# A change to a kernel

A Trainium2 kernel in raw Bass. Each change is traced through the code before it is run; then its result is given, and at the end why.

## The inputs

The reference program's inputs, by name, type and shape:

~~~text
x: float32 [16, 512, 128]
adj: float32 [16, 512, 512]
nodemask: float32 [16, 512]
L0_gnn_weight: float32 [5, 128, 128]
L0_gnn_w_ih: float32 [384, 128]
L0_gnn_w_hh: float32 [384, 128]
L0_gnn_b_ih: float32 [384]
L0_gnn_b_hh: float32 [384]
L0_ffn_gate_w: float32 [128, 16]
L0_ffn_gate_b: float32 [16]
L0_ffn_w1: float32 [16, 128, 256]
L0_ffn_b1: float32 [16, 256]
L0_ffn_w2: float32 [16, 256, 128]
L0_ffn_b2: float32 [16, 128]
L0_ffn_gamma: float32 [128]
L0_ffn_beta: float32 [128]
~~~

## The kernel

This version passes the check below. Parts that the changes do not touch are left out, as marked.

~~~python
import concourse.bass as bass
from concourse import mybir
from contextlib import ExitStack
FP32 = mybir.dt.float32
FP32R = mybir.dt.float32r
BF16 = mybir.dt.bfloat16
I32 = mybir.dt.int32
U32 = mybir.dt.uint32
ALU = mybir.AluOpType
ACT = mybir.ActivationFunctionType
AX = mybir.AxisListType
EPS = 1e-5
P = 128
def build(nc, x, adj, nodemask, weight, w_ih, w_hh, b_ih, b_hh, gate_w, gate_b, w1, b1, w2, b2, gamma, beta, out):
    B, N, D = x.shape
    L = weight.shape[0]
    E, _, F = w1.shape
    K = 2
    C = N // P
    FC = F // P
    T = B * N
    S = 2
    G = B // S
    ST = S * L
    ROW = D + 2
    REGION = T + P
# ... lines 27 to 32 left out
    LOADS = 8
    dispatched = nc.dram_tensor("dispatched", [E * REGION + P, ROW], FP32, kind="Internal").ap()
    result = nc.dram_tensor("result", [K * T, D], FP32, kind="Internal").ap()
    ctx = ExitStack()
    with ctx:
        def sb(name, shape, dt=FP32):
            return ctx.enter_context(nc.sbuf_tensor(name, shape, dt))
        def sem(name):
            return ctx.enter_context(nc.semaphore(name))
        ident = sb("ident", [P, P])
        lower = sb("lower", [P, P], BF16)
        ones = sb("ones", [P, P], BF16)
# ... lines 45 to 47 left out
        pad = sb("pad", [P, ROW])
# ... lines 49 to 51 left out
        w_fused_hi = sb("w_fused_hi", [P, L, 3 * D], FP32R)
        w_fused_lo = sb("w_fused_lo", [P, L, 3 * D], FP32R)
        w_hh_hi = sb("w_hh_hi", [P, 3 * D], FP32R)
        w_hh_lo = sb("w_hh_lo", [P, 3 * D], FP32R)
        gate_w_sb = sb("gate_w_sb", [P, E])
# ... lines 57 to 59 left out
        w1_hi = sb("w1_hi", [P, E * F], FP32R)
        w1_lo = sb("w1_lo", [P, E * F], FP32R)
        w2_hi = sb("w2_hi", [P, E * FC * D], FP32R)
        w2_lo = sb("w2_lo", [P, E * FC * D], FP32R)
        x1 = sb("x1", [P, B * C, D])
        norm2_all = sb("norm2_all", [P, B * C, 2])
        base_e = sb("base_e", [P, E])
        adj_raw = [sb(f"adj_raw{s}", [P, C, N]) for s in range(S)]
        edges_all = sb("edges_all", [P, S * C * N], FP32R)
        edges = [edges_all[:, s * C * N:(s + 1) * C * N].rearrange("p (c n) -> p c n", c=C) for s in range(S)]
        h = [sb(f"h{s}", [P, N]) for s in range(S)]
        halves = sb("halves", [P, S, 4, N], FP32R)
        h_hi, h_lo = ([halves[:, s, i, :] for s in range(S)] for i in (0, 1))
        ht_hi, ht_lo = ([halves[:, s, i, :].rearrange("p (c d) -> p c d", c=C) for s in range(S)] for i in (2, 3))
        agg_hi = sb("agg_hi", [P, N], FP32R)
        agg_lo = sb("agg_lo", [P, N], FP32R)
# ... lines 76 to 81 left out
        held = sb("held", [P, 1])
        held_pool = sb("held_pool", [P, 1])
        stat1 = sb("stat1", [P, C, 6])
        norm1 = [sb(f"norm1{s}", [P, C, 2]) for s in range(S)]
        norm2 = [sb(f"norm2{s}", [P, C, 2]) for s in range(S)]
        stat2 = sb("stat2", [P, C, 6])
        payload = [sb(f"payload{s}", [P, C, K, ROW]) for s in range(S)]
        xfT = sb("xfT", [P, N])
        logits = sb("logits", [P, C, E])
        top = sb("top", [P, C, 8])
        top_at = sb("top_at", [P, C, 8], U32)
        chosen = sb("chosen", [P, C, K])
        onehot = sb("onehot", [P, C, K, E])
        both = sb("both", [P, C * E], BF16)
        margin = sb("margin", [P, C, K])
        place = sb("place", [P, C, E])
        picked = sb("picked", [P, C, K, E])
        slots_f = sb("slots_f", [P, C, K])
        slots = [sb(f"slots{s}", [P, C * K], U32) for s in range(S)]
        region_e = sb("region_e", [P, E])
# ... lines 102 to 112 left out
        clipped = sb("clipped", [P, 2, 2])
        tile_map = d_sb[0:1, 0:4 * P].bitcast(I32)
        pad_rows = sb("pad_rows", [1, E], I32)
        bias_raw = sb("bias_raw", [E, F + D])
        bias_hi = sb("bias_hi", [E, F + D], FP32R)
# ... lines 118 to 136 left out
        weight_raw = adj_raw[1][:, 0:2, :].rearrange("p c n -> p (c n)")[:, 0:L * D].rearrange("p (l e) -> p l e", l=L)
        w_ih_raw = h[0][:, 0:3 * D].rearrange("p (g e) -> p g e", g=3)
        w_hh_raw = h[1][:, 0:3 * D].rearrange("p (g e) -> p g e", g=3)
        weightT = adj_raw[1][:, 2:4, :].rearrange("p c n -> p (c n)")[:, 0:L * D].rearrange("p (l e) -> p l e", l=L)
        w_ihT = d_sb[:, 0:3 * D]
        raw = [payload[0][:, :, :, :].rearrange("p c k r -> p (c k r)")[:, 0:1024],
# ... lines 143 to 148 stand in the diff
        loaded_consts = sem("loaded_consts")
        loaded_x0 = sem("loaded_x0")
# ... lines 151 to 157 stand in the diff
        w_transposed = sem("w_transposed")
        w_copied = sem("w_copied")
# ... lines 160 to 163 left out
        edges_ready = [sem(f"edges_ready{s}") for s in range(S)]
        agg_done, r_done, in_done, z_done, t_done = (sem(f"{n}_done") for n in ("agg", "r", "in", "z", "t"))
        r_ready, z_ready, n_ready = (sem(f"{n}_ready") for n in "rzn")
        rh_done, pre_n_ready, d_ready, zd_ready, h_ready = (sem(n) for n in ("rh_done", "pre_n_ready", "d_ready", "zd_ready", "h_ready"))
        agg_hi_ready, agg_lo_ready = sem("agg_hi_ready"), sem("agg_lo_ready")
        h_hi_ready, h_lo_ready = sem("h_hi_ready"), sem("h_lo_ready")
        ht_hi_ready, ht_lo_ready = sem("ht_hi_ready"), sem("ht_lo_ready")
        stat1_ready, aggr1_ready, norm1_ready, rstd1_ready, xn_ready = (sem(n) for n in ("stat1_ready", "aggr1_ready", "norm1_ready", "rstd1_ready", "xn_ready"))
        prep_t_done, h_copied = sem("prep_t_done"), sem("h_copied")
        power1_ready, power2_ready, power3_ready = (sem(f"power{i}_ready") for i in (1, 2, 3))
        x1_ready, stat2_ready, aggr2_ready, norm2_ready, rstd2_ready = (sem(n) for n in ("x1_ready", "stat2_ready", "aggr2_ready", "norm2_ready", "rstd2_ready"))
        payload_ready, post_t_done, xfT_ready, logits_done = (sem(n) for n in ("payload_ready", "post_t_done", "xfT_ready", "logits_done"))
        gate_weight_ready, both_ready, prefix_done, route = (sem(n) for n in ("gate_weight_ready", "both_ready", "prefix_done", "route"))
        slots_ready = sem("slots_ready")
        row_sent = [sem(f"row_sent{s}") for s in range(S)]
        stored = sem("stored")
        loaded_bias = sem("loaded_bias")
        bias_split_hi, bias_split = sem("bias_split_hi"), sem("bias_split")
        bias_zeroed, bias_placed = sem("bias_zeroed"), sem("bias_placed")
        mapping, mapped, map_done, map_ready = sem("mapping"), sem("mapped"), sem("map_done"), sem("map_ready")
        padded = sem("padded")
# ... lines 185 to 193 left out
        x_beta_ready, yn_ready, scaled_ready, final_ready = (sem(n) for n in ("x_beta_ready", "yn_ready", "scaled_ready", "final_ready"))
        final_stored = [sem(f"final_stored{q}") for q in range(RING)]
# ... lines 196 to 218 stand in the diff
            with eng.Fori(1, G - 1) as g:
                for k in range(ST):
                    step(g, k, False, False)
            for k in range(ST):
                step(G - 1, k, False, True)
        def pairs(eng, unit):
            for p in range(-2, SLOTS):
                unit(p, p)
            with eng.Fori(1, PAIRS // SLOTS - 1) as i:
                for u in range(SLOTS):
                    unit(i * SLOTS + u, SLOTS + u)
            for p in range(PAIRS - SLOTS, PAIRS + 2):
                unit(p, p)
# ... lines 232 to 242 stand in the diff
                unit(b, b)
            with eng.Fori(0, turns) as i:
                for q in range(RING):
# ... lines 246 to 251 stand in the diff
            sp.dma_start(w_ih_raw, w_ih.rearrange("(g f) e -> f g e", f=D)).then_inc(loaded_weights, 16)
            sp.dma_start(w_hh_raw, w_hh.rearrange("(g f) e -> f g e", f=D)).then_inc(loaded_weights, 16)
# ... lines 254 to 257 left out
            sp.dma_start(x1[:, 0:S * C, :], x_rows[:, 0:S * C, :]).then_inc(loaded_x0, 16)
            sp.dma_start(adj_raw[0][:, :, :], adj[0].rearrange("(c p) j -> p c j", p=P)).then_inc(loaded_adj[0], 16)
            sp.wait_ge(w_fused, L)
            sp.dma_start(adj_raw[1][:, :, :], adj[1].rearrange("(c p) j -> p c j", p=P)).then_inc(loaded_adj[1], 16)
            sp.dma_start(x1[:, S * C:, :], x_rows[:, S * C:, :]).then_inc(loaded_x, 16)
            sp.dma_start(gate_w_sb[:, :], gate_w).then_inc(loaded_consts, 16)
            sp.dma_start(bias_raw[:, 0:F], b1).then_inc(loaded_bias, 16)
            sp.dma_start(bias_raw[:, F:F + D], b2).then_inc(loaded_bias, 16)
            sp.wait_ge(consts_set, CONSTS)
            sp.dma_start(dispatched[E * REGION:E * REGION + P, :], pad[:, :]).then_inc(padded, 16)
            for dst, src in ((gate_b_sb, gate_b), (gamma_sb, gamma), (beta_sb, beta)):
                sp.dma_start(dst[:, :], src.rearrange("(a n) -> a n", a=1).to_broadcast([P, src.shape[0]])).then_inc(loaded_consts, 16)
            for i in range(2, LOADS):
                src = w_piece(i)
                sp.wait_ge(experts_split, i - 1)
                sp.dma_start(raw[i % 2][:, :].rearrange("p (a b) -> p a b", a=src.shape[1]), src).then_inc(loaded_raw[i % 2], 16)
            with sp.Fori(1, G) as g:
                for s in range(S):
                    sp.wait_ge(edges_ready[s], g)
                    sp.dma_start(adj_raw[s][:, :, :], adj[bass.ds(g * S + s, 1), :, :].rearrange("b (c p) j -> p (b c) j", p=P)).then_inc(loaded_adj[s], 16)
            sp.wait_ge(bias_zeroed, 2)
            for part, row in ((bias_hi[:, :].bitcast(FP32), 0), (bias_lo[:, :], 32)):
# ... lines 280 to 288 stand in the diff
                for u in range(SLOTS):
                    if reused:
                        sp.wait_ge(res_sent[u], i * 2 * 16)
                    for j, row in enumerate(tile_values(sp, i * (2 * SLOTS) + (2 * u + 2 * P), 2, E * REGION)):
                        sp.dma_start(slot[u][:, j, :], dispatched[bass.ds(row, P), :]).then_inc(slot_loaded[u], 16)
# ... lines 294 to 314 left out
        def _(pool):
# ... lines 316 to 343 left out
            def low_part(s, i):
                pool.wait_ge(h_hi_ready, i + 1)
                pool.tensor_tensor(h_lo[s], h[s][:, :], h_hi[s].bitcast(FP32), ALU.subtract).then_inc(h_lo_ready, 1)
            def rstd1_of(g, s):
                rstd_of(post_index(g, s), norm1_ready, norm1[s], power1_ready, rstd1_ready)
            def rstd2_of(g, s):
                rstd_of(post_index(g, s), norm2_ready, norm2[s], power2_ready, rstd2_ready)
            def send_rows(g, s, half):
                i = post_index(g, s)
                pool.wait_ge(consts_set, 4)
                pool.wait_ge(slots_ready, i + 1)
                pool.wait_ge(gate_weight_ready, i + 1)
                for c in range(half * C // 2, (half + 1) * C // 2):
                    for k in range(K):
                        pool.indirect_dma_start(
# ... lines 359 to 395 stand in the diff
                pool.wait_ge(row_sent[s], G * C * K * 16)
            pool.sem_inc(all_sent, 1)
            def hold(n, static):
                if static:
                    pool.wait_ge(pool_held, n)
                pool.tensor_tensor(held_pool[:, :], exponent[:, 0:1], exponent[:, 0:1], ALU.add).then_inc(pool_held, 1)
# ... lines 402 to 427 left out
        def _(pe):
            def mm3(ps, w_hi, w_lo, v_hi, v_lo, start, stop):
                pe.matmul(ps, lhsT=w_hi, rhs=v_lo, start=start, stop=False)
                pe.matmul(ps, lhsT=w_lo, rhs=v_hi, start=False, stop=False)
                return pe.matmul(ps, lhsT=w_hi, rhs=v_hi, start=False, stop=stop)
            R, Z, NN = (slice(i * D, (i + 1) * D) for i in range(3))
# ... lines 434 to 449 left out
            def aggregate(st, g, s):
                pe.wait_ge(ht_lo_ready, st + 1)
                pe.wait_ge(agg_lo_ready, st)
                for c in range(C):
                    pe.matmul(ps_agg[:, :], lhsT=ht_lo[s][:, c, :], rhs=edges[s][:, c, :], start=(c == 0), stop=False)
                    last = pe.matmul(ps_agg[:, :], lhsT=ht_hi[s][:, c, :], rhs=edges[s][:, c, :], start=False, stop=(c == C - 1))
                last.then_inc(agg_done, 1)
            def hidden_gates(st, s):
                pe.wait_ge(h_lo_ready, st + 1)
                pe.wait_ge(rh_done, st)
                mm3(ps_hn[:, :], w_hh_hi[:, NN], w_hh_lo[:, NN], h_hi[s], h_lo[s], True, True)
# ... lines 461 to 472 stand in the diff
                    last = pe.transpose(ps_prep[:, c * P:(c + 1) * P], xn[s][:, c, :], ident[:, :])
                last.then_inc(prep_t_done, 1)
# ... lines 475 to 503 stand in the diff
                    elif k + 1 < S:
# ... lines 505 to 530 stand in the diff
                transpose_prepared(0, s)
            pe.wait_ge(edges_ready[0], 1)
# ... lines 533 to 541 stand in the diff
                for j in range(2):
                    last = pe.matmul(ps_post[0:1, (i * 2 + j) * P:(i * 2 + j + 1) * P], lhsT=clipped[:, i, j:j + 1], rhs=ident[:, :], start=True, stop=True)
            last.then_inc(map_done, 1)
            pe.wait_ge(map_ready, 2)
            pe.wait_ge(bias_placed, 4 * 16)
            pe.wait_ge(experts_split, LOADS)
            def experts_of(p):
                return tile_values(pe, p * 2, 2, E - 1)
            def unit(p, static):
# ... lines 551 to 554 left out
                if up:
# ... lines 556 to 558 left out
                    for j in range(2):
                        o = ps_up[q][:, j * F:(j + 1) * F]
                        hi, lo = (xs[q][:, j * P:(j + 1) * P] for xs in (xs_hi, xs_lo))
# ... lines 562 to 599 left out
        def _(act):
            def copy(o, i):
                return act.activation(o, i, ACT.Copy)
# ... lines 603 to 611 left out
            def prepared(g, s, i):
                act.wait_ge(xn_ready, post_index(g, s) + 1)
                copy(ht_hi[s], xn[s][:, :, :]).then_inc(ht_hi_ready, 1)
                act.wait_ge(prep_t_done, post_index(g, s) + 1)
                copy(h[s][:, :], ps_prep[:, :]).then_inc(h_copied, 1)
                copy(h_hi[s], ps_prep[:, :]).then_inc(h_hi_ready, 1)
            def split_agg(st):
                act.wait_ge(agg_done, st + 1)
                copy(agg_hi[:, :], ps_agg[:, :]).then_inc(agg_hi_ready, 1)
            def normalised(out_of, x, norm):
                for c in range(C):
                    last = act.activation(out_of(c), x(c), ACT.Identity, bias=norm[:, c, 0:1], scale=norm[:, c, 1:2])
                return last
            def prep_norm(g, s):
                i = post_index(g, s)
                act.wait_ge(rstd1_ready, i + 1)
                normalised(lambda c: xn[s][:, c, :], lambda c: x1[:, bass.ds(i * C + c, 1), :], norm1[s]).then_inc(xn_ready, 1)
# ... lines 629 to 644 stand in the diff
                act.activation(payload[s][:, :, :, D], margin[:, :, :], ACT.Sigmoid).then_inc(gate_weight_ready, 1)
            def step(g, k, first, last):
                st = g * ST + k
                s = k % S
# ... lines 649 to 654 stand in the diff
                act.wait_ge(pre_n_ready, st + 1)
                for i in range(2):
                    half = slice(i * N // 2, (i + 1) * N // 2)
# ... lines 658 to 679 stand in the diff
                prep_norm(0, s)
            for s in range(S):
                prepared(0, s, s)
            split_agg(0)
# ... lines 684 to 691 stand in the diff
                    act.wait_ge(up_done, p + 1)
                    if static >= 2:
                        act.wait_ge(hid_t_done, p - 1)
                    act.activation(hid[q], ps_up[q][:, :].rearrange("p (j f) -> p j f", j=2), ACT.Relu).then_inc(hid_ready, 1)
                if 0 <= static - 1 < PAIRS:
# ... lines 697 to 700 left out
                    copy(hid_hi[r], ps_hid[r][:, :]).then_inc(hid_hi_ready, 1)
                if 0 <= static + 2 < PAIRS:
                    act.wait_ge(xs_t_done, p + 3)
                    copy(xs_hi[q], ps_xs[q][:, 0:2 * P]).then_inc(xs_hi_ready, 1)
# ... lines 705 to 723 left out
        def _(dve):
# ... lines 725 to 728 left out
            v.tensor_copy(w_ihT, ps_in[:, 0:3 * D]).then_inc(w_copied, 1)
            v.tensor_copy(weightT[:, 0:4, :].rearrange("p l e -> p (l e)"), ps_r[:, :]).then_inc(w_copied, 1)
            v.tensor_copy(weightT[:, 4, :], ps_z[:, 0:D]).then_inc(w_copied, 1)
            v.wait_ge(bias_ready, 1)
            v.tensor_tensor(bias_rz[:, :], cols[:, 0:2], cols[:, 3:5], ALU.add).then_inc(w_copied, 1)
            v.wait_ge(w_hi_ready, 1)
            v.tensor_tensor(w_hh_lo[:, :], ps_hn[:, 0:3 * D], w_hh_hi[:, :].bitcast(FP32), ALU.subtract).then_inc(w_lo_ready, 1)
            fused_bank = [ps_t, ps_prep, ps_post, ps_r, ps_z]
# ... lines 737 to 746 stand in the diff
                    last = v.bn_aggr(norm[:, c, :], stat[:, c, :])
                last.then_inc(aggr_ready, 1)
                v.wait_ge(aggr_ready, i + 1)
# ... lines 750 to 759 stand in the diff
            def split_agg(st):
                v.wait_ge(agg_hi_ready, st + 1)
                v.tensor_tensor(agg_lo[:, :], ps_agg[:, :], agg_hi[:, :].bitcast(FP32), ALU.subtract).then_inc(agg_lo_ready, 1)
            def post_x1(g, s):
                i = post_index(g, s)
                v.wait_ge(t_done, g * ST + ST - S + s + 1)
                for c in range(C):
                    b = i * C + c
# ... lines 768 to 779 stand in the diff
                v.tensor_copy(payload[s][:, :, :, D + 1].bitcast(I32), dest[:, bass.ds(i * C, C), :])
# ... lines 781 to 787 stand in the diff
                    v.wait_ge(route, i * ROUTE_STEPS + done[0])
                    if then_max:
# ... lines 790 to 800 stand in the diff
                        last = v.max_index(top_at[:, c, :], top[:, c, :], logits[:, c, :])
                    chain(last)
                    chain(v.tensor_copy(chosen[:, :, :], top_at[:, :, 0:K]))
# ... lines 804 to 865 stand in the diff
            v.wait_ge(loaded_x, 16)
# ... lines 867 to 877 stand in the diff
                ins.then_inc(mapping, 1)
                v.wait_ge(mapping, steps[0])
            v.wait_ge(slots_ready, B)
            v.tensor_copy(pad_rows[:, :], base_e[0:1, :]).then_inc(map_ready, 1)
            chain(v.tensor_tensor(count_f[:, :], base_e[:, :], region_e[:, :], ALU.subtract))
            chain(v.tensor_scalar(count_i[:, :], count_f[:, :], float(P - 1), None, ALU.add))
            chain(v.tensor_scalar(count_i[:, :], count_i[:, :], 7, None, ALU.arith_shift_right))
# ... lines 885 to 960 left out
~~~

## The check

Each version is built for the chip and then run in the instruction-level simulator with its race detector on. The run must end, and the outputs must be finite and agree with the reference within bounds. A version can fail by a data race, a semaphore race, a deadlock, NaN or inf, wrong values, a read of memory that it has not written, or a refusal by the build. The simulator fills memory that was never written with NaN and refuses most reads of bytes that still belong to an earlier tile.

## Change 1, to the kernel above

~~~diff
--- before.py
+++ after.py
@@ -143,6 +143,7 @@
                payload[1][:, :, :, :].rearrange("p c k r -> p (c k r)")[:, 0:1024]]
         bank = [ctx.enter_context(nc.psum_tensor(f"bank{i}", [P, 512], FP32)) for i in range(8)]
         ps_agg, ps_r, ps_z, ps_in, ps_hn, ps_t, ps_prep, ps_post = bank
+        post_bank = [ps_post, ps_prep]
         ps_up, ps_hid, ps_down, ps_xs = bank[0:2], bank[2:4], bank[4:6], bank[6:8]
         loaded_weights = sem("loaded_weights")
         loaded_rows = sem("loaded_rows")
@@ -151,7 +152,7 @@
         loaded_x = sem("loaded_x")
         loaded_adj = [sem(f"loaded_adj{s}") for s in range(S)]
         loaded_raw = [sem(f"loaded_raw{s}") for s in range(2)]
-        raw_used = sem("raw_used")
+        expert_hi_ready = sem("expert_hi_ready")
         experts_split = sem("experts_split")
         consts_set = sem("consts_set")
         ident_ready = sem("ident_ready")
@@ -196,23 +197,41 @@
         def post_index(g, s):
             return g * S + s
         block = ctx.enter_context(nc.Block())
-        PREP_STAT = {2: 0, 5: 1}
-        PREP_NORM = {3: 0, 6: 1}
-        POST_STAT = {0: 0, 1: 1}
-        POST_NORM = {0: 0, 2: 1}
-        POST_T = {1: 0, 4: 1}
-        POST_GATE = {2: 0, 5: 1}
-        POST_TOP = {3: 0, 6: 1}
-        POST_COUNT = {3: 0, 6: 1}
-        POST_PLACE = {4: 0, 7: 1}
-        SEND = {4: (0, 0), 5: (0, 1), 7: (1, 0), 8: (1, 1)}
+        VECTOR_WORK = {
+            (0, "a"): ["x1"], (0, "b"): ["post_stats 0"],
+            (1, "a"): ["post_moments 0"], (1, "b"): ["post_stats 1"],
+            (2, "a"): ["post_moments 1", "prep_stats 0"], (2, "b"): ["prep_moments 0"],
+            (3, "a"): ["logits 0"], (3, "b"): ["chosen 0"],
+            (4, "a"): ["places 0"], (4, "b"): ["slots 0"],
+            (5, "a"): ["logits 1"], (5, "b"): ["chosen 1"],
+            (6, "a"): ["places 1"], (6, "b"): ["slots 1"],
+            (7, "a"): ["prep_stats 1"], (7, "b"): ["prep_moments 1"],
+            (8, "a"): ["edges 0"], (8, "b"): ["edges 1"],
+            (9, "a"): ["edges 2"], (9, "b"): ["edges 3", "x1"]}
+        POST_RSTD, PREP_RSTD = {1: 0, 2: 1}, {2: 0, 7: 1}
+        POST_NORM, PREP_NORM = {1: 0, 2: 1}, {3: 0, 8: 1}
+        POST_T, POST_GATE, POST_COUNT = {2: 0, 3: 1}, {3: 0, 4: 1}, {4: 0, 6: 1}
+        POST_COPY, POST_WEIGHT = {2: 0, 3: 1}, {4: 0, 6: 1}
+        SEND = {4: (0, 0), 5: (0, 1), 6: (1, 0), 7: (1, 1)}
+        assert S == 2 and ST == 10
         CONSTS = 15
-        TOP_STEPS, ROUTE_STEPS = 5, 9
+        ROUTE_STARTS = (0, 2, 5, 8)
+        ROUTE_STEPS = 9
         def w_piece(i):
             half = i % (LOADS // 2)
             if i < LOADS // 2:
                 return w1.rearrange("e h f -> h e f")[:, half * 4:half * 4 + 4, :]
             return w2.rearrange("e (c p) d -> p (e c) d", p=P)[:, half * 8:half * 8 + 8, :]
+        def before(g, k, first, last):
+            if k == 0 and first:
+                return None
+            return g * ST + (k - 1), (k - 1) % S, (g if k else g - 1), (k - 1) % ST >= ST - S, not (last and k > 0)
+        def expert_piece(i):
+            hi, lo = (w1_hi, w1_lo) if i < LOADS // 2 else (w2_hi, w2_lo)
+            return hi, lo, slice(i % (LOADS // 2) * 1024, (i % (LOADS // 2) + 1) * 1024)
+        def expert_hi(i):
+            hi, _, part = expert_piece(i)
+            return hi[:, part]
         def groups(eng, step):
             for k in range(ST):
                 step(0, k, True, False)
@@ -232,11 +251,13 @@
         def loads_until(p, static):
             u = static % SLOTS
             return (p - u) * (2 * 16 // SLOTS) + 2 * 16
+        def map_values(eng, values, most):
+            _, loaded = nc.values_load_multi_w_load_instructions(
+                values, engines=[eng.engine], min_val=0, max_val=most, bass_reorder=False,
+                skip_runtime_bounds_check_because="sums of counts from 0 on that the shapes bound, or clipped to these bounds on the chip")
+            return loaded
         def tile_values(eng, at, n, most):
-            _, values = nc.values_load_multi_w_load_instructions(
-                tile_map[0:1, bass.ds(at, n)], engines=[eng.engine], min_val=0, max_val=most, bass_reorder=False,
-                skip_runtime_bounds_check_because="the map is a sum of counts from 0 on, clipped to these bounds on the chip")
-            return values
+            return map_values(eng, tile_map[0:1, bass.ds(at, n)], most)
         def batches(eng, unit):
             first, turns = RING + 1, (B - 3 - (RING + 1)) // RING
             for b in range(-3, first):
@@ -246,6 +267,10 @@
                     unit(i * RING + (first + q), first + q)
             for b in range(first + turns * RING, B + 2):
                 unit(b, b)
+        def pad_regions(eng, half):
+            for e in range(half * E // 2, (half + 1) * E // 2, 2):
+                for row in map_values(eng, pad_rows[0:1, e:e + 2], E * REGION - P):
+                    eng.dma_start(dispatched[bass.ds(row, P), :], pad[:, :]).then_inc(padded, 16)
         @block.sync
         def _(sp):
             sp.dma_start(weight_raw, weight.rearrange("l d e -> d l e")).then_inc(loaded_weights, 16)
@@ -280,9 +305,7 @@
                 for parts, at, width in ((b1_parts, 0, F), (b2_parts, F, D)):
                     sp.dma_start(parts[row:row + 1, :].bitcast(FP32).rearrange("o (e f) -> o e f", e=E), part[:, at:at + width]).then_inc(bias_placed, 16)
             sp.wait_ge(map_ready, 2)
-            for e in range(E):
-                row = sp.value_load(pad_rows[0:1, e:e + 1], min_val=e * REGION, max_val=e * REGION + T)
-                sp.dma_start(dispatched[bass.ds(row, P), :], pad[:, :]).then_inc(padded, 16)
+            pad_regions(sp, 0)
             sp.wait_ge(padded, (E + 1) * 16)
             sp.wait_ge(all_sent, 1)
             def load_slots(i, reused):
@@ -359,37 +382,44 @@
                             out=dispatched[:, :],
                             out_offset=bass.IndirectOffsetOnAxis(ap=slots[s][:, c * K + k:c * K + k + 1], axis=0),
                             in_=payload[s][:, c, k, :], in_offset=None).then_inc(row_sent[s], 16)
+            def split_lo(i):
+                _, lo, part = expert_piece(i)
+                pool.wait_ge(expert_hi_ready, i + 1)
+                pool.tensor_tensor(lo[:, part], raw[i % 2], expert_hi(i).bitcast(FP32), ALU.subtract).then_inc(experts_split, 1)
             def step(g, k, first, last):
-                if not first and k in POST_STAT:
-                    rstd2_of(g - 1, POST_STAT[k])
-                if not last and k in PREP_STAT:
-                    rstd1_of(g + 1, PREP_STAT[k])
+                if not first and k in POST_RSTD:
+                    rstd2_of(g - 1, POST_RSTD[k])
+                if not last and k in PREP_RSTD:
+                    rstd1_of(g + 1, PREP_RSTD[k])
+                if not last and not first and k == ST - 1:
+                    sent(g)
                 if not (last and k >= ST - S):
                     low_part(k % S, g * ST + k + S)
                 if not first and k in SEND:
                     send_rows(g - 1, *SEND[k])
+                if first and k < LOADS:
+                    split_lo(k)
+                if first and k == LOADS:
+                    pool.wait_ge(loaded_bias, 32)
+                    pool.tensor_copy(bias_hi[:, :], bias_raw[:, :]).then_inc(bias_split_hi, 1)
+                    pool.wait_ge(bias_split_hi, 1)
+                    pool.tensor_tensor(bias_raw[:, :], bias_raw[:, :], bias_hi[:, :].bitcast(FP32), ALU.subtract).then_inc(bias_split, 1)
+            def sent(g):
+                for s in range(S):
+                    pool.wait_ge(row_sent[s], g * C * K * 16)
             for s in range(S):
                 rstd1_of(0, s)
             for s in range(S):
                 low_part(s, s)
-            for i in range(LOADS):
-                pool.wait_ge(loaded_raw[i % 2], (i // 2 + 1) * 16)
-                hi, lo = ((w1_hi, w1_lo) if i < LOADS // 2 else (w2_hi, w2_lo))
-                part = slice(i % (LOADS // 2) * 1024, (i % (LOADS // 2) + 1) * 1024)
-                pool.tensor_copy(hi[:, part], raw[i % 2]).then_inc(raw_used, 1)
-                pool.wait_ge(raw_used, i + 1)
-                pool.tensor_tensor(lo[:, part], raw[i % 2], hi[:, part].bitcast(FP32), ALU.subtract).then_inc(experts_split, 1)
-            pool.wait_ge(loaded_bias, 32)
-            pool.tensor_copy(bias_hi[:, :], bias_raw[:, :]).then_inc(bias_split_hi, 1)
-            pool.wait_ge(bias_split_hi, 1)
-            pool.tensor_tensor(bias_raw[:, :], bias_raw[:, :], bias_hi[:, :].bitcast(FP32), ALU.subtract).then_inc(bias_split, 1)
             groups(pool, step)
             pool.wait_ge(z_done, G * ST)
             pool.wait_ge(bias_split, 1)
             pool.memset(b1_parts[:, :].bitcast(FP32), 0.0).then_inc(bias_zeroed, 1)
+            sent(G - 1)
+            for s in range(S):
+                rstd2_of(G - 1, s)
             pool.memset(b2_parts.bitcast(FP32), 0.0).then_inc(bias_zeroed, 1)
             for s in range(S):
-                rstd2_of(G - 1, s)
                 for half in range(2):
                     send_rows(G - 1, s, half)
             for s in range(S):
@@ -461,12 +491,13 @@
                 pe.wait_ge(z_ready, st)
                 mm3(ps_r[:, :], w_hh_hi[:, R], w_hh_lo[:, R], h_hi[s], h_lo[s], True, False)
                 mm3(ps_z[:, :], w_hh_hi[:, Z], w_hh_lo[:, Z], h_hi[s], h_lo[s], True, False)
-            def input_gates(st, l):
-                pe.wait_ge(agg_lo_ready, st + 1)
-                mm3(ps_r[:, :], w_fused_hi[:, l, R], w_fused_lo[:, l, R], agg_hi[:, :], agg_lo[:, :], False, True).then_inc(r_done, 1)
-                pe.wait_ge(pre_n_ready, st)
-                mm3(ps_in[:, :], w_fused_hi[:, l, NN], w_fused_lo[:, l, NN], agg_hi[:, :], agg_lo[:, :], True, True).then_inc(in_done, 1)
-                mm3(ps_z[:, :], w_fused_hi[:, l, Z], w_fused_lo[:, l, Z], agg_hi[:, :], agg_lo[:, :], False, True).then_inc(z_done, 1)
+            def transpose_h(previous, half):
+                st, s = previous[:2]
+                pe.wait_ge(h_ready, st * 2 + half + 1)
+                for c in range(half * C // 2, (half + 1) * C // 2):
+                    last = pe.transpose(ps_t[:, c * P:(c + 1) * P], h[s][:, c * P:(c + 1) * P], ident[:, :])
+                if half:
+                    last.then_inc(t_done, 1)
             def transpose_prepared(g, s):
                 pe.wait_ge(xn_ready, post_index(g, s) + 1)
                 for c in range(C):
@@ -475,29 +506,52 @@
             def transpose_post(g, s):
                 i = post_index(g, s)
                 pe.wait_ge(payload_ready, i + 1)
-                pe.wait_ge(slots_ready, i)
                 for c in range(C):
-                    last = pe.transpose(ps_post[:, c * P:(c + 1) * P], payload[s][:, c, 0, 0:D], ident[:, :])
+                    last = pe.transpose(post_bank[s][:, c * P:(c + 1) * P], payload[s][:, c, 0, 0:D], ident[:, :])
                 last.then_inc(post_t_done, 1)
             def gate(g, s):
                 i = post_index(g, s)
                 pe.wait_ge(xfT_ready, i + 1)
                 for c in range(C):
-                    last = pe.matmul(ps_post[:, c * E:(c + 1) * E], lhsT=xfT[:, c * P:(c + 1) * P], rhs=gate_w_sb[:, :], start=True, stop=True)
+                    last = pe.matmul(post_bank[s][:, c * E:(c + 1) * E], lhsT=xfT[:, c * P:(c + 1) * P], rhs=gate_w_sb[:, :], start=True, stop=True)
                 last.then_inc(logits_done, 1)
             def count(g, s):
                 i = post_index(g, s)
                 pe.wait_ge(both_ready, i + 1)
-                pe.matmul(ps_post[:, 0:C * E], lhsT=lower[:, :], rhs=both[:, :], start=True, stop=False, skip_group_check=True)
+                pe.matmul(post_bank[s][:, 0:C * E], lhsT=lower[:, :], rhs=both[:, :], start=True, stop=False, skip_group_check=True)
                 for c in range(1, C):
-                    pe.matmul(ps_post[:, c * E:C * E], lhsT=ones[:, :], rhs=both[:, 0:(C - c) * E], start=False, stop=(c == C - 1), skip_group_check=True)
+                    pe.matmul(post_bank[s][:, c * E:C * E], lhsT=ones[:, :], rhs=both[:, 0:(C - c) * E], start=False, stop=(c == C - 1), skip_group_check=True)
                 for c in range(C):
-                    last = pe.matmul(ps_post[:, C * E:(C + 1) * E], lhsT=ones[:, :], rhs=both[:, c * E:(c + 1) * E], start=False, stop=(c == C - 1), skip_group_check=True)
+                    last = pe.matmul(post_bank[s][:, C * E:(C + 1) * E], lhsT=ones[:, :], rhs=both[:, c * E:(c + 1) * E], start=False, stop=(c == C - 1), skip_group_check=True)
                 last.then_inc(prefix_done, 1)
             def step(g, k, first, last):
                 st = g * ST + k
-                s, l = k % S, k // S
-                input_gates(st, l)
+                l = k // S
+                previous = before(g, k, first, last)
+                pe.wait_ge(agg_lo_ready, st + 1)
+                mm3(ps_r[:, :], w_fused_hi[:, l, R], w_fused_lo[:, l, R], agg_hi[:, :], agg_lo[:, :], False, True).then_inc(r_done, 1)
+                if previous:
+                    if k == 1:
+                        if not first:
+                            pe.wait_ge(x1_ready, g * S)
+                    elif k == 0:
+                        pe.wait_ge(x1_ready, g * S - 1)
+                    else:
+                        pe.wait_ge(ht_lo_ready, st + 1)
+                    transpose_h(previous, 0)
+                pe.wait_ge(pre_n_ready, st)
+                mm3(ps_in[:, :], w_fused_hi[:, l, NN], w_fused_lo[:, l, NN], agg_hi[:, :], agg_lo[:, :], True, True).then_inc(in_done, 1)
+                if previous:
+                    transpose_h(previous, 1)
+                    if previous[3] and previous[4]:
+                        transpose_prepared(previous[2] + 1, previous[1])
+                mm3(ps_z[:, :], w_fused_hi[:, l, Z], w_fused_lo[:, l, Z], agg_hi[:, :], agg_lo[:, :], False, True).then_inc(z_done, 1)
+                if not first and k in POST_COUNT:
+                    count(g - 1, POST_COUNT[k])
+                if not first and k in POST_GATE:
+                    gate(g - 1, POST_GATE[k])
+                if not first and k in POST_T:
+                    transpose_post(g - 1, POST_T[k])
                 if not (last and k == ST - 1):
                     if k == ST - 1:
                         pe.wait_ge(edges_ready[0], g + 2)
@@ -505,26 +559,6 @@
                         pe.wait_ge(edges_ready[k + 1], g + 1)
                     aggregate(st + 1, g, (k + 1) % S)
                     hidden_gates(st + 1, (k + 1) % S)
-                if not first and k in POST_T:
-                    transpose_post(g - 1, POST_T[k])
-                if not first and k in POST_GATE:
-                    gate(g - 1, POST_GATE[k])
-                if not first and k in POST_COUNT:
-                    count(g - 1, POST_COUNT[k])
-                if k == 0:
-                    if not first:
-                        pe.wait_ge(x1_ready, g * S)
-                elif k == ST - 1:
-                    pe.wait_ge(x1_ready, g * S + 1)
-                else:
-                    pe.wait_ge(ht_lo_ready, st + 2)
-                for c in range(C):
-                    if c % (C // 2) == 0:
-                        pe.wait_ge(h_ready, st * 2 + c // (C // 2) + 1)
-                    t = pe.transpose(ps_t[:, c * P:(c + 1) * P], h[s][:, c * P:(c + 1) * P], ident[:, :])
-                t.then_inc(t_done, 1)
-                if k >= ST - S and not last:
-                    transpose_prepared(g + 1, s)
             for s in range(S):
                 if s:
                     pe.wait_ge(h_hi_ready, s)
@@ -533,9 +567,13 @@
             aggregate(0, 0, 0)
             hidden_gates(0, 0)
             groups(pe, step)
+            pe.wait_ge(x1_ready, G * S - 1)
+            for half in range(2):
+                transpose_h((G * ST - 1, S - 1), half)
             for s in range(S):
                 transpose_post(G - 1, s)
                 gate(G - 1, s)
+            for s in range(S):
                 count(G - 1, s)
             pe.wait_ge(mapped, 1)
             for i in range(2):
@@ -629,16 +667,12 @@
             def post_norm(g, s):
                 i = post_index(g, s)
                 act.wait_ge(rstd2_ready, i + 1)
-                if isinstance(g, int) and g == 0:
-                    act.wait_ge(experts_split, LOADS)
-                else:
-                    act.wait_ge(row_sent[s], g * C * K * 16)
                 normalised(lambda c: payload[s][:, c, :, 0:D],
                            lambda c: x1[:, bass.ds(i * C + c, 1), :].to_broadcast([P, K, D]), norm2[s]).then_inc(payload_ready, 1)
             def post_copy(g, s):
                 i = post_index(g, s)
                 act.wait_ge(post_t_done, i + 1)
-                copy(xfT[:, :], ps_post[:, :]).then_inc(xfT_ready, 1)
+                copy(xfT[:, :], post_bank[s][:, :]).then_inc(xfT_ready, 1)
             def gate_weights(g, s):
                 i = post_index(g, s)
                 act.wait_ge(both_ready, i + 1)
@@ -649,6 +683,15 @@
                 act.wait_ge(r_done, st + 1)
                 act.wait_ge(rh_done, st)
                 act.activation(r_sb[:, :], ps_r[:, :], ACT.Sigmoid, bias=bias_rz[:, 0:1]).then_inc(r_ready, 1)
+                previous = before(g, k, first, last)
+                if previous:
+                    pst, ps, pg, last_layer, followed = previous
+                    act.wait_ge(t_done, pst + 1)
+                    if not last_layer:
+                        copy(ht_hi[ps], ps_t[:, :].rearrange("p (c d) -> p c d", c=C)).then_inc(ht_hi_ready, 1)
+                        copy(h_hi[ps], h[ps][:, :]).then_inc(h_hi_ready, 1)
+                    elif followed:
+                        prepared(pg + 1, ps, pst + 2)
                 act.wait_ge(z_done, st + 1)
                 act.wait_ge(zd_ready, st * 2)
                 act.activation(z_sb[:, :], ps_z[:, :], ACT.Sigmoid, bias=bias_rz[:, 1:2]).then_inc(z_ready, 1)
@@ -658,22 +701,17 @@
                     act.activation(n_sb[:, half], t_sb[:, half], ACT.Tanh, bias=cols[:, 2:3]).then_inc(n_ready, 1)
                 if not (last and k == ST - 1):
                     split_agg(st + 1)
+                if not first and k in POST_COPY:
+                    post_copy(g - 1, POST_COPY[k])
+                if not first and k in POST_WEIGHT:
+                    gate_weights(g - 1, POST_WEIGHT[k])
+                if not first and k in POST_NORM:
+                    post_norm(g - 1, POST_NORM[k])
                 if not last and k in PREP_NORM:
                     prep_norm(g + 1, PREP_NORM[k])
-                if not first and k in POST_NORM:
-                    post_norm(g - 1, POST_NORM[k])
-                if k < ST - S:
-                    act.wait_ge(h_ready, st * 2 + 2)
-                    copy(h_hi[s], h[s][:, :]).then_inc(h_hi_ready, 1)
-                    act.wait_ge(t_done, st + 1)
-                    copy(ht_hi[s], ps_t[:, :].rearrange("p (c d) -> p c d", c=C)).then_inc(ht_hi_ready, 1)
-                elif not last:
-                    act.wait_ge(t_done, st + 1)
-                    prepared(g + 1, s, st + 2)
-                if not first and k in POST_T:
-                    post_copy(g - 1, POST_T[k])
-                if not first and k in POST_COUNT:
-                    gate_weights(g - 1, POST_COUNT[k])
+                if first and k < LOADS:
+                    act.wait_ge(loaded_raw[k % 2], (k // 2 + 1) * 16)
+                    copy(expert_hi(k), raw[k % 2]).then_inc(expert_hi_ready, 1)
             act.wait_ge(bias_ready, 1)
             act.wait_ge(loaded_x0, 16)
             for s in range(S):
@@ -684,8 +722,12 @@
             groups(act, step)
             for s in range(S):
                 post_norm(G - 1, s)
+            for s in range(S):
                 post_copy(G - 1, s)
+            for s in range(S):
                 gate_weights(G - 1, s)
+            act.wait_ge(map_ready, 1)
+            pad_regions(act, 1)
             def unit(p, static):
                 q = static % 2
                 if 0 <= static < PAIRS:
@@ -737,10 +779,12 @@
             for l in range(L):
                 v.wait_ge(w_hi_ready, l + 2)
                 v.tensor_tensor(w_fused_lo[:, l, :], fused_bank[l][:, 0:3 * D], w_fused_hi[:, l, :].bitcast(FP32), ALU.subtract).then_inc(w_lo_ready, 1)
-            def make_edges(g, s):
-                v.wait_ge(loaded_adj[s], (g + 1) * 16)
-                v.tensor_scalar(edges[s][:, :, :], adj_raw[s][:, :, :], 0.0, None, ALU.not_equal).then_inc(edges_ready[s], 1)
-            def aggregate_stats(stat, norm, stat_ready, aggr_ready, ready, i):
+            def make_edges(g, s, chunks):
+                return v.tensor_scalar(edges[s][:, chunks, :], adj_raw[s][:, chunks, :], 0.0, None, ALU.not_equal)
+            def stats(stat, i, ready):
+                for c in range(C):
+                    v.bn_stats(stat[:, c, :], x1[:, bass.ds(i * C + c, 1), :]).then_inc(ready, 1)
+            def moments(stat, norm, stat_ready, aggr_ready, ready, i):
                 v.wait_ge(stat_ready, (i + 1) * C)
                 v.memset(held[:, :], 0.0)
                 for c in range(C):
@@ -750,10 +794,16 @@
                 v.tensor_scalar(norm[:, :, 0], norm[:, :, 0], -1.0, None, ALU.mult)
                 v.tensor_scalar(norm[:, :, 1], norm[:, :, 1], EPS, None, ALU.add).then_inc(ready, 1)
             def prep_stats(g, s):
-                i = post_index(g, s)
-                for c in range(C):
-                    v.bn_stats(stat1[:, c, :], x1[:, bass.ds(i * C + c, 1), :]).then_inc(stat1_ready, 1)
-                aggregate_stats(stat1, norm1[s], stat1_ready, aggr1_ready, norm1_ready, i)
+                stats(stat1, post_index(g, s), stat1_ready)
+            def prep_moments(g, s):
+                moments(stat1, norm1[s], stat1_ready, aggr1_ready, norm1_ready, post_index(g, s))
+            def post_stats(g, s):
+                i = post_index(g, s)
+                v.wait_ge(x1_ready, i + 1)
+                v.memset(held[:, :], 0.0)
+                stats(stat2, i, stat2_ready)
+            def post_moments(g, s):
+                moments(stat2, norm2[s], stat2_ready, aggr2_ready, norm2_ready, post_index(g, s))
             def prepared(g, s, i):
                 v.wait_ge(ht_hi_ready, i + 1)
                 v.tensor_tensor(ht_lo[s], xn[s][:, :, :], ht_hi[s].bitcast(FP32), ALU.subtract).then_inc(ht_lo_ready, 1)
@@ -768,12 +818,6 @@
                     last = v.scalar_tensor_tensor(x1[:, bass.ds(b, 1), :], ps_t[:, c * P:(c + 1) * P], cols[:, bass.ds(6 + b, 1)],
                                                   x1[:, bass.ds(b, 1), :], ALU.mult, ALU.add)
                 last.then_inc(x1_ready, 1)
-            def post_stats(g, s):
-                i = post_index(g, s)
-                v.wait_ge(x1_ready, i + 1)
-                for c in range(C):
-                    v.bn_stats(stat2[:, c, :], x1[:, bass.ds(i * C + c, 1), :]).then_inc(stat2_ready, 1)
-                aggregate_stats(stat2, norm2[s], stat2_ready, aggr2_ready, norm2_ready, i)
             def post_dest(g, s):
                 i = post_index(g, s)
                 v.wait_ge(payload_ready, i + 1)
@@ -781,7 +825,7 @@
                 v.tensor_copy(norm2_all[:, bass.ds(i * C, C), :], norm2[s][:, :, :])
             def post_gate(g, s, part):
                 i = post_index(g, s)
-                done = [0 if part == 0 else TOP_STEPS]
+                done = [ROUTE_STARTS[part]]
                 def chain(ins, then_max=False):
                     done[0] += 1
                     ins.then_inc(route, 1)
@@ -790,11 +834,12 @@
                         v.memset(held[:, :], 0.0)
                 if part == 0:
                     v.wait_ge(logits_done, i + 1)
-                    chain(v.tensor_tensor(logits[:, :, :], ps_post[:, 0:C * E].rearrange("p (c e) -> p c e", c=C),
+                    chain(v.tensor_tensor(logits[:, :, :], post_bank[s][:, 0:C * E].rearrange("p (c e) -> p c e", c=C),
                                           gate_b_sb[:, None, :].to_broadcast([P, C, E]), ALU.add), True)
                     for c in range(C):
                         last = v.max(top[:, c, :], logits[:, c, :])
-                    chain(last)
+                    chain(last, True)
+                elif part == 1:
                     v.tensor_tensor(margin[:, :, 0], top[:, :, 0], top[:, :, 1], ALU.subtract)
                     v.tensor_tensor(margin[:, :, 1], top[:, :, 1], top[:, :, 0], ALU.subtract)
                     for c in range(C):
@@ -804,62 +849,81 @@
                     chain(v.tensor_tensor(onehot[:, :, :, :], iota_e[:, None, None, :].to_broadcast([P, C, K, E]),
                                           chosen[:, :, :, None].to_broadcast([P, C, K, E]), ALU.is_equal))
                     v.tensor_tensor(both[:, :].rearrange("p (c e) -> p c e", c=C), onehot[:, :, 0, :], onehot[:, :, 1, :], ALU.add).then_inc(both_ready, 1)
-                else:
+                elif part == 2:
                     v.wait_ge(prefix_done, i + 1)
-                    chain(v.tensor_tensor(place[:, :, :], ps_post[:, 0:C * E].rearrange("p (c e) -> p c e", c=C),
+                    chain(v.tensor_tensor(place[:, :, :], post_bank[s][:, 0:C * E].rearrange("p (c e) -> p c e", c=C),
                                           base_e[:, None, :].to_broadcast([P, C, E]), ALU.add))
-                    chain(v.tensor_tensor(base_e[:, :], ps_post[:, C * E:(C + 1) * E], base_e[:, :], ALU.add))
+                    chain(v.tensor_tensor(base_e[:, :], post_bank[s][:, C * E:(C + 1) * E], base_e[:, :], ALU.add))
                     for k in range(K):
                         last = v.tensor_tensor(picked[:, :, k, :], onehot[:, :, k, :], place[:, :, :], ALU.mult)
-                    chain(last)
+                    chain(last, True)
+                else:
                     chain(v.tensor_reduce(slots_f[:, :, :], picked[:, :, :, :], AX.X, ALU.add))
                     v.tensor_copy(slots[s][:, :].rearrange("p (c k) -> p c k", c=C), slots_f[:, :, :]).then_inc(slots_ready, 1)
-                assert done[0] == (ROUTE_STEPS if part else TOP_STEPS)
-            def extras(g, k, first, last):
-                if not first and k in POST_STAT:
-                    post_stats(g - 1, POST_STAT[k])
-                if not last and k in PREP_STAT:
-                    prep_stats(g + 1, PREP_STAT[k])
-                if not first and k in POST_TOP:
-                    post_dest(g - 1, POST_TOP[k])
-                    post_gate(g - 1, POST_TOP[k], 0)
-                if not first and k in POST_PLACE:
-                    post_gate(g - 1, POST_PLACE[k], 1)
-                if not last and k >= ST - S:
-                    v.wait_ge(agg_done, g * ST + k + 1)
-                    make_edges(g + 1, k % S)
+                assert done[0] == (*ROUTE_STARTS[1:], ROUTE_STEPS)[part]
+            def extras(g, k, at, first, last):
+                for work in VECTOR_WORK.get((k, at), []):
+                    name, _, n = work.partition(" ")
+                    n = int(n or 0)
+                    if name == "x1":
+                        if not (first and k == 0):
+                            post_x1(*((g, 0) if k else (g - 1, 1)))
+                    elif name == "edges":
+                        if not last:
+                            s, half = divmod(n, 2)
+                            if half == 0:
+                                v.wait_ge(loaded_adj[s], (g + 2) * 16)
+                                v.wait_ge(agg_done, g * ST + ST - S + s + 1)
+                            made = make_edges(g + 1, s, slice(half * C // 2, (half + 1) * C // 2))
+                            if half:
+                                made.then_inc(edges_ready[s], 1)
+                    elif name.startswith("prep"):
+                        if not last:
+                            (prep_stats if name == "prep_stats" else prep_moments)(g + 1, n)
+                    elif not first:
+                        if name == "logits":
+                            post_dest(g - 1, n)
+                        if name in PARTS:
+                            post_gate(g - 1, n, PARTS.index(name))
+                        else:
+                            (post_stats if name == "post_stats" else post_moments)(g - 1, n)
+            PARTS = ("logits", "chosen", "places", "slots")
             def step(g, k, first, last):
                 st = g * ST + k
                 s = k % S
                 halves_of = [slice(i * N // 2, (i + 1) * N // 2) for i in range(2)]
                 v.wait_ge(r_ready, st + 1)
                 v.scalar_tensor_tensor(t_sb[:, :], ps_hn[:, :], cols[:, 5:6], r_sb[:, :], ALU.add, ALU.mult).then_inc(rh_done, 1)
+                previous = before(g, k, first, last)
+                if previous:
+                    pst, ps, pg, last_layer, followed = previous
+                    if not last_layer:
+                        v.wait_ge(ht_hi_ready, pst + 3)
+                        v.tensor_tensor(ht_lo[ps], ps_t[:, :].rearrange("p (c d) -> p c d", c=C), ht_hi[ps].bitcast(FP32), ALU.subtract).then_inc(ht_lo_ready, 1)
+                    elif followed:
+                        prepared(pg + 1, ps, pst + 2)
                 v.wait_ge(in_done, st + 1)
                 v.wait_ge(rh_done, st + 1)
                 v.tensor_tensor(t_sb[:, :], ps_in[:, :], t_sb[:, :], ALU.add).then_inc(pre_n_ready, 1)
-                extras(g, k, first, last)
+                extras(g, k, "a", first, last)
                 for i, half in enumerate(halves_of):
                     v.wait_ge(n_ready, st * 2 + i + 1)
                     v.tensor_tensor(d_sb[:, half], h[s][:, half], n_sb[:, half], ALU.subtract).then_inc(d_ready, 1)
+                if not (last and k == ST - 1):
+                    split_agg(st + 1)
                 for i, half in enumerate(halves_of):
                     v.wait_ge(d_ready, st * 2 + i + 1)
                     v.tensor_tensor(d_sb[:, half], d_sb[:, half], z_sb[:, half], ALU.mult).then_inc(zd_ready, 1)
                 for i, half in enumerate(halves_of):
                     v.wait_ge(zd_ready, st * 2 + i + 1)
                     v.tensor_tensor(h[s][:, half], n_sb[:, half], d_sb[:, half], ALU.add).then_inc(h_ready, 1)
-                if not (last and k == ST - 1):
-                    split_agg(st + 1)
-                if k < ST - S:
-                    v.wait_ge(ht_hi_ready, st + 3)
-                    v.tensor_tensor(ht_lo[s], ps_t[:, :].rearrange("p (c d) -> p c d", c=C), ht_hi[s].bitcast(FP32), ALU.subtract).then_inc(ht_lo_ready, 1)
-                else:
-                    post_x1(g, s)
-                    if not last:
-                        prepared(g + 1, s, st + 2)
+                extras(g, k, "b", first, last)
             v.wait_ge(loaded_x0, 16)
             for s in range(S):
-                make_edges(0, s)
+                v.wait_ge(loaded_adj[s], 16)
+                make_edges(0, s, slice(0, C)).then_inc(edges_ready[s], 1)
                 prep_stats(0, s)
+                prep_moments(0, s)
             for s in range(S):
                 prepared(0, s, s)
             split_agg(0)
@@ -867,11 +931,14 @@
             v.wait_ge(loaded_consts, 64)
             v.wait_ge(consts_set, CONSTS)
             groups(v, step)
+            post_x1(G - 1, S - 1)
             for s in range(S):
                 post_stats(G - 1, s)
+                post_moments(G - 1, s)
+            for s in range(S):
                 post_dest(G - 1, s)
-                post_gate(G - 1, s, 0)
-                post_gate(G - 1, s, 1)
+                for part in range(len(PARTS)):
+                    post_gate(G - 1, s, part)
             steps = [0]
             def chain(ins):
                 steps[0] += 1
~~~

### Trace

1. The hunks, in order.
- Bank and semaphore names: `post_bank = [ps_post, ps_prep]`; `raw_used` becomes `expert_hi_ready`.
- Tables: `VECTOR_WORK` and new `POST_*`, `PREP_*`, `SEND`; `ROUTE_STARTS = (0, 2, 5, 8)`; helpers `before`, `expert_piece`, `expert_hi`.
- Map reads: `map_values`, `pad_regions`. SP pads half 0, ACT pads half 1, on semaphore `padded`.
- Pool: `split_lo` in group 0, `sent(g)` replaces ACT's `row_sent` wait; the rstd steps move.
- PE: h of step st-1 is transposed in step st; the post work is moved and uses two banks; the tail is reordered.
- ACT: copies of the previous state, new order of post work, `expert_hi` copies; tail loops split by stage.
- DVE: `stats` and `moments` split, `post_gate` in four parts, edges in halves, `split_agg` earlier; tail per s.

2. `ps_t` reuse. In step k >= 2 PE waits `ht_lo_ready >= st + 1` before `transpose_h(previous, 0)`. The starts give 2 increments, and the state of step p gives number p+3. The last content is that of st-2, number st+1, so it matches. At k=0 of group g the content is state 8 of g-1, read by `post_x1(g-1, 0)`, whose count is 2(g-1)+1 = 2g-1 = `g * S - 1`. At k=1 the content is state 9, count 2g. After the groups, `x1_ready >= G * S - 1` comes from (9,"b"). All three counts close.

3. Does `before` give the right layer? At k=0, g=1: pst=9, s=1, pg=0, `(k - 1) % ST` = 9, followed. At k=9: pst=g*10+8, s=0, followed unless last. `prepared(pg + 1, ...)` uses index pst+2 and DVE waits `ht_hi_ready` pst+3; ACT's prior copies number pst+2. Consistent.

4. Could the steps deadlock? In step st, PE issues r, half 0, in, half 1, z. ACT waits `r_done`, then `t_done >= pst + 1`. DVE waits `r_ready`, then `ht_hi_ready`, and `h_ready` of pst came from DVE's previous step. Pool's step st-1 low part needs ACT's h_hi copy in step st, and PE needs the result only in `hidden_gates(st + 1)` later in step st. Pool k=2 waits norm1 from DVE (2,"b") before its low part, needed by PE at the end of step 3. At k=3 PE `gate(0)` needs xfT from ACT's tail of step 2, before aggregate; that tail needs `post_t_done` from PE step 2. DVE (3,"a") needs `logits_done`, issued before PE's aggregate of that step. (4,"a") needs `prefix_done`, whose count waits on `both_ready` from (3,"b"). (6,"a") has the same shape with (5,"b"). No cycle is found.

5. Edges. (8,"a") waits `agg_done` g*10+9, which PE issues in step 7; (9,"a") waits g*10+10, issued in step 8. PE step 9 waits `edges_ready[0] >= g + 2`, raised in (8,"b"); step 0 of the next group waits `edges_ready[1]`, raised in (9,"b"). The SP adjacency loads follow the raw loads, whose last waits for `experts_split >= 6`, pool step 5. That is before step 8.

6. Is `payload` safe without ACT's old waits? In group 0 pool issues `split_lo(0..7)`, and only in group 1, k=1, `rstd2_of(0, 0)`; ACT's `post_norm` waits `rstd2_ready`. Later, `sent(g)` at k=9 waits g*C*K*16, the rows of groups 0..g-1, before `rstd2_of(g, s)`. After the groups `sent(G - 1)` precedes both rstd2 calls. That closes through pool's queue, given that its later instructions, with their waits, complete after the earlier reads. `slots[s]` is rewritten after `payload_ready`, on the same chain.

7. `post_bank[1]`, that is `ps_prep`: prepared transposes occur in steps 9 and 0, ACT reads them in those steps, and `transpose_post(., 1)` at k=3 waits for a later ACT increment, `payload_ready`. DVE's last read is (6,"a"), before step 9 on PE, where `pre_n_ready` has passed. `xfT`: `post_copy(.,1)` waits `post_t_done`, and PE issues `gate(.,0)` before that transpose both in step 3 and in the tail. Closed.

8. Shared routing buffers inside the groups. `both` is rewritten at (5,"b") after `prefix_done` was waited on at (4,"a"). `margin` has one copy for both s. ACT reads it in `gate_weights(g-1, 0)` at step 4; DVE rewrites it at (5,"b") after `n_ready` of step 5, an ACT increment issued after that read. Fine here. At s=1 ACT reads in step 6 and the next rewrite is in the next group.

9. Is `margin` protected in the tail too? ACT now issues both `post_norm`, both `post_copy`, then `gate_weights(G-1, 0)` and `gate_weights(G-1, 1)`. The first waits `both_ready >= i + 1` and reads `margin[:, :, :]` into column D of the payload.
DVE runs s=0: parts 0 to 3, then s=1. Its waits from there to the rewrite are:
- `payload_ready >= i + 1` for s=1, incremented by ACT's second `post_norm`, before any gate weight;
- `logits_done` for s=1, from PE `gate(G - 1, 1)`, which needs only xfT from ACT's second `post_copy`, again before the gate weights;
- `route`, DVE's own.
In s=0 part 2 it also waits `prefix_done`, from PE `count(G-1, 0)`, which waits for `both_ready`, a DVE increment.
Then part 1 of s=1 issues `v.tensor_tensor(margin[:, :, 0], top[:, :, 0], top[:, :, 1], ALU.subtract)`. Nothing in this chain follows ACT's read of `margin` for s=0.

10. Was this order given before? Formerly ACT ran norm, copy, gate weights for s=0, then `post_norm` for s=1; DVE's `payload_ready` for s=1 thus came after the s=0 read of `margin`. The split loops in ACT's tail remove that edge. The Trainium skill's "Architecture — The Big Picture" says engines are parallel and ordered only through semaphores, so the two accesses are unordered. In time ACT probably reads first, since DVE has places, slots and logits between; values would likely be right, yet the race detector goes by order.

11. Remaining places. `pad_regions(act, 1)` runs after `map_ready >= 1`, raised by the `pad_rows` copy; the padded total stays (E+1)*16, from 4 calls of pairs if E=8. `ROUTE_STARTS` counts: part 0 has 2 chains, part 1 has 3, part 2 has 3, part 3 has 1; total 9. Good. The ACT copy into FP32R and the pool subtract are ordered by `expert_hi_ready`.

12. Weighing: steps, counts and build appear sound. The one fault is the write of `margin` by DVE for the last s=1 against ACT's sigmoid read for s=0, unordered on every schedule. A data race report is forecast.

Verdict before the run: it fails with a data race (chance of passing: 8 in 100).

### Result

The version failed with a data race.

~~~text
RaceCondition: Single-core race (core 0)
WRITE(margin) without proper synchronization with prior op READ(margin) which is Activation instruction #751, but this WRITE is only synchronized with Activation instructions through #750.
Prior Instruction I-6413 : ACT Activation wait:S[both_ready]>=15 out=[dt.float32@payload0_set+128:[[1040, 128], [130, 8]]] in=[dt.float32@margin_set:[[8, 128], [1, 8]], 0, 1, 0] func=ActivationFunctionType.Sigmoid  update:S[gate_weight_ready]++1
Current Instruction I-8624 : DVE TensorTensor out=[dt.float32@margin_set:[[8, 128], [2, 4]]] in=[dt.float32@top_set:[[32, 128], [8, 4]], dt.float32@top_set+1:[[32, 128], [8, 4]]] op=AluOpType.subtract 
~~~

## Trying a fix

Step 9 of the trace already found this: ACT #751 is the `gate_weights(G - 1, 0)` read of `margin`, with `both_ready` >= 15. DVE's write for s=1 is ordered only through #750. One repair is a DVE wait on `gate_weight_ready` before part 1 rewrites the buffer; there it keeps ACT's split tail.

~~~diff
--- before.py
+++ after.py
@@ -841,4 +841,5 @@
                     chain(last, True)
                 elif part == 1:
+                    v.wait_ge(gate_weight_ready, i)
                     v.tensor_tensor(margin[:, :, 0], top[:, :, 0], top[:, :, 1], ALU.subtract)
                     v.tensor_tensor(margin[:, :, 1], top[:, :, 1], top[:, :, 0], ALU.subtract)
~~~

Before unit i writes `margin`, `gate_weight_ready` >= i proves that ACT has read unit i-1; for the last s=1 that is the sigmoid at `both_ready` >= 15. In the groups ACT reaches it in step 4 or 6, before (5,"b") or the next (3,"b"). In the tail it needs only s=0's `both_ready` and ACT's earlier norms and copies, so no cycle appears. The remaining risk is a second fault in the large change that this report hid. Chance of passing: 86 in 100.

The patched version passed the check.

The pass confirms that the wait closes the reported pair and that no second fault hid behind it in the simulator; the patched version was not run on a chip. The patch cures the fault. It gives up a little freedom in the tail: DVE's s = 1 `margin` write now waits for ACT's s = 0 sigmoid. Inside the groups `n_ready` already gave that order, so the wait there adds none.

## Why change 1 failed

Engines are ordered only through semaphores, as "Architecture — The Big Picture" has it, so a single buffer that one engine reads and another rewrites needs, before the rewrite, a wait for an increment that follows the last read. Before the change, the s = 1 `payload_ready` increment stood behind ACT's s = 0 gate weights and supplied it. A chip has the same unordered pair. An early write would give wrong gate weights for s = 0, but ACT likely reads first; not run.

The trace in hindsight. The forecast was right, and steps 9 and 10 decided it. The counts recomputed hold: `ROUTE_STARTS` sums 2, 3, 3, 1 to 9; `x1_ready` is 2g-1 at k = 0 and 2g at k = 1; the edges wait for g*10+9 and g*10+10. Step 11's "if E=8" is not met: the four `w1` pieces of `w_piece` take 4 experts each, so E is 16 and `map_values` is called 8 times for the padding, not 4. The total of (E+1)*16 holds for any E that is a multiple of 4. The second `map_ready` increment is not printed. The patched version differs only by one DVE wait, so its pass settles in the simulator, for that version, the doubts on deadlock, `ps_prep`, `xfT` and `payload`. Step 10's timing remark was not tested.

To carry over. When a tail that handled one item at a time is split into loops by stage, list for each single-copy buffer the semaphore that used to place its reader before the next item's writer, and check that this increment, or another that the writer waits for, still follows the read.
